# Stacked attention, MLP and normalisation layers over a batch of four

A Trainium2 kernel in raw Bass, and a series of changes to it. Each change is traced through the code, then its result is given.

Each engine runs its own instruction stream, and semaphores alone order the streams; `Tally` turns a stage's declared increments into the absolute counts that later stages wait for. In a small attention stage the tensor engine projects queries, keys and values into PSUM banks, and the scalar and vector engines drain them into `kT`, `q_res` and `v_two` or `v_four`. Scores go through masking, row maxima, exponentials, transposes and copies into `pT`, and `times_v` then multiplies them with the values. `_bank_uses` numbers the uses of the projection banks; `a_proj` counts the projections written and `a_pout` the ones drained. Buffers indexed by `b % 2` hold two batches, and waits on `a_scores`, `a_pv`, `a_max` or, for `oT`, `a_proj` guard their reuse.

## The inputs

The reference program's inputs, by name, type and shape:

~~~text
x: float32 [4, 256, 256]
ctx_2048: float32 [4, 256, 256]
mask_BxS2_ik0: int32 [4, 256]
mask_1x1xSxS2_fc1: float32 [1, 1, 256, 256]
mask_Bx1xSxS2_ff1: float32 [4, 1, 256, 256]
mask_Bx1xSxS2_ff0: float32 [4, 1, 256, 256]
L0_xattn_q_w: float32 [256, 256]
L0_xattn_q_b: float32 [256]
L0_xattn_kv_w: float32 [256, 512]
L0_xattn_kv_b: float32 [512]
L0_xattn_out_w: float32 [256, 256]
L0_xattn_out_b: float32 [256]
L0_xattn_postnorm_w: float32 [256]
L0_xattn_mlp_w1: float32 [256, 1024]
L0_xattn_mlp_b1: float32 [1024]
L0_xattn_mlp_w2: float32 [1024, 256]
L0_xattn_mlp_b2: float32 [256]
L1_xattn_ln1_scale: float32 [256]
L1_xattn_ln1_offset: float32 [256]
L1_xattn_wq1: float32 [256, 2048]
L1_xattn_bq1: float32 [2048]
L1_xattn_wk1: float32 [256, 2048]
L1_xattn_bk1: float32 [2048]
L1_xattn_wv1: float32 [256, 2048]
L1_xattn_bv1: float32 [2048]
L1_xattn_wo1: float32 [2048, 256]
L1_xattn_bo1: float32 [256]
L1_xattn_bias_k1: float32 [1, 1, 16, 128]
L1_xattn_bias_v1: float32 [1, 1, 16, 128]
L1_xattn_ln2_scale: float32 [256]
L1_xattn_ln2_offset: float32 [256]
L1_xattn_wq2: float32 [256, 2048]
L1_xattn_bq2: float32 [2048]
L1_xattn_wk2: float32 [256, 2048]
L1_xattn_bk2: float32 [2048]
L1_xattn_wv2: float32 [256, 2048]
L1_xattn_bv2: float32 [2048]
L1_xattn_wo2: float32 [2048, 256]
L1_xattn_bo2: float32 [256]
L1_xattn_bias_k2: float32 [1, 1, 16, 128]
L1_xattn_bias_v2: float32 [1, 1, 16, 128]
L1_xattn_ln_mlp_scale: float32 [256]
L1_xattn_ln_mlp_offset: float32 [256]
L1_xattn_w_fc1: float32 [256, 1024]
L1_xattn_b_fc1: float32 [1024]
L1_xattn_w_fc2: float32 [1024, 256]
L1_xattn_b_fc2: float32 [256]
L2_xattn_ln1_s: float32 [256]
L2_xattn_ln1_b: float32 [256]
L2_xattn_w_qkv: float32 [256, 768]
L2_xattn_b_qkv: float32 [768]
L2_xattn_w_ao: float32 [256, 256]
L2_xattn_b_ao: float32 [256]
L2_xattn_ln2_s: float32 [256]
L2_xattn_ln2_b: float32 [256]
L2_xattn_w_q: float32 [256, 256]
L2_xattn_b_q: float32 [256]
L2_xattn_w_kv: float32 [256, 512]
L2_xattn_b_kv: float32 [512]
L2_xattn_w_co: float32 [256, 256]
L2_xattn_b_co: float32 [256]
L2_xattn_ln3_s: float32 [256]
L2_xattn_ln3_b: float32 [256]
L2_xattn_w1: float32 [256, 1024]
L2_xattn_b1: float32 [1024]
L2_xattn_w2: float32 [1024, 256]
L2_xattn_b2: float32 [256]
L3_xattn_Wq: float32 [256, 256]
L3_xattn_bq: float32 [256]
L3_xattn_Wk: float32 [256, 64]
L3_xattn_bk: float32 [64]
L3_xattn_Wv: float32 [256, 64]
L3_xattn_bv: float32 [64]
L3_xattn_Wo: float32 [256, 256]
L3_xattn_bo: float32 [256]
L3_xattn_gamma: float32 [256]
L3_xattn_beta: float32 [256]
~~~

## The kernel

This version passes the check below. Parts that the changes do not touch are left out, as marked.

~~~python
from contextlib import ExitStack
import concourse.bass as bass
from concourse import mybir
ALU = mybir.AluOpType
ACT = mybir.ActivationFunctionType
AX = mybir.AxisListType
F32 = mybir.dt.float32
I32 = mybir.dt.int32
P = 128
B = 4
T = 256
D = 256
KT = D // P
QT = T // P
F = 4 * D
FT = F // P
QUAD = 4
PROBS = 8
TURNED = 12
BIG = -1.0e30
HIGHEST = 3.0e38
KQ_BANK = [2, 2, 3, 2]
V_BANK = [3, 4]
G1, H1 = 4, 4
K1 = T + 1
COLS = ["q0", "k0", "b10", "post", "ln1s", "ln1o", "ln2s", "ln2o", "lnms", "lnmo", "b11",
        "l2s1", "l2b1", "q2", "k2", "l2s2", "l2b2", "q2c", "k2c", "l2s3", "l2b3", "b12", "q3", "k3",
        "bq1", "bk1", "key1", "bq2", "bk2", "key2"]
WIDTHS = dict.fromkeys(COLS, KT) | dict.fromkeys(["b10", "b11", "b12"], FT) | {"k3": 1} | dict.fromkeys(
    ["bq1", "bk1", "key1", "bq2", "bk2", "key2"], G1 * H1)
ROWS = ["v0", "o0", "m0", "o1", "o2", "m1", "v2", "o2s", "v2c", "o2c", "m2", "v3", "o3", "gamma", "beta"]
COL_AT = {n: sum(WIDTHS[m] for m in COLS[:i]) for i, n in enumerate(COLS)}
NCOL = sum(WIDTHS.values())
class Tally:
    def __init__(self, base, per):
        self.base, self.per = {n: base.get(n, 1) for n in per}, per
    def at(self, name, turn, k=0):
        return turn * self.per[name] + (self.base[name] + k)
    def since(self, name, turn, k):
        return self.at(name, turn, max(k, 0))
class Small:
    def __init__(self, name, kv=KT, res=2, kinds="mult", scale=1.0, vrow="", orow="", w=0, self_kv=False,
# ... lines 43 to 53 left out
        self.vw = 256 if res == 2 else 64
        self.uses = self._bank_uses()
    def unit(self, u):
        b, n = divmod(u, self.units)
        i, n = divmod(n, QUAD * self.tile_vqs)
        half, n = divmod(n, QUAD * self.res)
        return b, i, half, n // QUAD, n % QUAD
    def pv_step(self, vq):
        return 2 * vq + 1 + self.lag + 2 if self.at_once == 2 else vq + self.lag + 1
    def tile_step(self, tile):
        return self.pv_step((tile + 1) * self.tile_vqs - 1)
    def y_step(self, b):
        return self.tile_step(2 * b + 1) + (2 if self.at_once == 2 else 1)
    def last_step(self):
        return self.y_step(B - 1) + 1
    def loads(self):
        return ["q"] + [f"k{i}" for i in range(2 if self.kv == 4 else 1)] + [f"v{i}" for i in range(self.kv // 2)]
    def projected(self, gs):
        b, s = divmod(gs, self.steps)
        at = [0, 1, 5] if self.at_once == 2 else range(len(self.loads()))
        return [(n, b + 1) for n, x in zip(self.loads(), at) if x == s and b + 1 < B]
    def _bank_uses(self):
        out = [(n, 0) for n in self.loads()]
        for gs in range(self.last_step() + 1):
            out += [("y", b) for b in range(B) if self.y_step(b) == gs]
            out += self.projected(gs)
        return out
    def use(self, what, b):
        return self.uses.index((what, b))
    def bank_of(self, m):
        n = len(self.loads())
        return [7, 2, 3, 4, 5][m] if m < n else 7
    def by_vector(self, u):
        return u % QUAD in self.vector_copies
    def copied(self, u):
        mine = sum(self.by_vector(x) == self.by_vector(u) for x in range(u + 1))
        return ("a_toutv" if self.by_vector(u) else "a_tout"), mine
SLOT = 32
SMALL = [
# ... lines 93 to 97 left out
def build(nc, a):
    ctx = ExitStack()
    with ctx:
        def sb(name, shape, dt=F32):
            return ctx.enter_context(nc.sbuf_tensor(name, shape, dt))
        sems = {}
        def sem(name):
            if name not in sems:
                sems[name] = ctx.enter_context(nc.semaphore(name))
            return sems[name]
        bank = [ctx.enter_context(nc.psum_tensor(f"bank{i}", [P, 512], F32)) for i in range(8)]
# ... lines 109 to 155 left out
        mv = sb("mv", [P, B * QT, 2])
        ms = sb("ms", [P, B * QT])
        rstd = sb("rstd", [P, B * QT])
        def col(name, i):
            return cols[:, COL_AT[name] + i:COL_AT[name] + i + 1]
        def row(name):
            return rows[:, ROWS.index(name), :]
        def row2(name):
            return rows[:, ROWS.index(name):ROWS.index(name) + 1, :].to_broadcast([P, QT, D])
        base = {}
        def stage(turns, per):
            t = Tally(base, per)
            for n, v in per.items():
                base[n] = base.get(n, 1) + turns * v
            return t
        def small_stage(c):
            units, tiles, copies = B * c.units, 2 * B, sum(c.by_vector(u) for u in range(B * c.units))
            return stage(1, dict(
                a_maskin0=32 if c.name in ("2c", "3") else 0, a_maskin1=32 if c.name in ("2c", "3") else 0, a_mask=1 if c.name == "2" else B,
                a_proj=len(c.uses), a_pout=len(c.uses), a_scores=units,
                a_masked=units if c.kinds == "mult" else 0, a_max=units, a_exp=units, a_t=units,
                a_tout=units - copies, a_toutv=copies, a_pv=B * c.vqs, a_inv=tiles, a_recip=tiles, a_rt=tiles,
                a_rout=tiles, a_oout=tiles, a_resid=B, a_yout=B))
        def norm_stage(kind):
            n, turned, final = int(kind != "raw"), int(kind != "last"), int(kind == "last")
            st = stage(1, dict(l_bn=B * n, l_aggr=B * n, l_mv=B * n, l_ms=int(kind == "rms"), l_eps=n, l_rstd=n,
                               l_z=B * n, l_t=B * turned, l_h=B // 2 * turned, l_hv=B // 2 * turned,
                               l_out=B * final, l_store=16 * B * final))
            st.per |= dict(l_bn=n, l_aggr=n, l_mv=n)
            return st
        def mlp_stage():
            return stage(B, dict(m_h=FT, m_gelu=FT, m_y=1, m_resid=1, m_out=1))
        def wide_stage():
            return stage(G1 * B, dict(b_proj=6, b_kq=4, b_v=2, b_scores=2 * H1, b_rmax=2 * H1, b_negmax=H1,
                                      b_exp=2 * H1, b_recip=H1, b_probs=H1, b_t=H1, b_tout=H1, b_pv=H1,
                                      b_oout=H1, b_y=1, b_yout=1))
        def group_stage():
            return stage(G1, dict(c_qkv=16, c_bv=16, c_o=32, c_key=1, c_keyout=1))
        def key_stage():
            return stage(1, dict(d_t=2, d_tout=1, d_tvout=1, d_y=B, d_yout=B))
        S = {}
# ... lines 197 to 215 left out
        def end(st, name, turns=B):
            return S[st].base[name] + turns * S[st].per[name]
        block = ctx.enter_context(nc.Block())
        @block.sync
        def _(sp):
            def load(dst, src, name):
                sp.dma_start(dst, src).then_inc(sem(name), 16)
            for name in sorted(base):
# ... lines 224 to 228 left out
            load(marks[4][:, :], a["marks4"], "s_first")
            load(ctxT[:, :, :, :], a["ctxT"].rearrange("b p k t -> p b k t"), "s_ctx")
            load(mask_i[:, :, :].rearrange("p b t -> p (b t)"), a["mask"].to_broadcast([P, B * T]), "s_mask")
            load(rows[:, 0:2, :].rearrange("p r d -> p (r d)"), a["rows"][:, 0:2 * D].to_broadcast([P, 2 * D]), "s_const")
            load(ident[:, :], a["ident"], "s_const")
            load(w_o[0][:, :, :], a["wo_0"], "s_const")
            load(x_rows[:, :, :], a["x"], "s_const")
            load(rows[:, 2:, :].rearrange("p r d -> p (r d)"), a["rows"][:, 2 * D:].to_broadcast([P, (len(ROWS) - 2) * D]), "s_rows")
            def mlp_weights(n):
                load(w_m1[:, :, :], a[f"w1_{n}"], "s_wm")
                load(w_m2[:, :, :], a[f"w2_{n}"], "s_wm")
            def mask_loads(c, before):
                st = S["a" + c.name]
                for b in range(B):
                    if b < 2:
                        sp.wait_ge(sem("a_max"), end(before, "a_max", 1))
                    else:
                        sp.wait_ge(sem("a_max"), st.at("a_max", 0, (b - 1) * c.units))
                    load(mask_m[:, b % 2, :], a["mask_" + c.name][b], f"a_maskin{b % 2}")
            mlp_weights(0)
            for j in (1, 2):
                gs, bs = S[f"g1{j}"], S[f"b1{j}"]
                for g in range(G1):
                    sp.wait_ge(sem("b_proj"), bs.at("b_proj", g * B))
                    load(g_qkv[:, :, :, :], a[f"g{j}"][g], "c_qkv")
                    sp.wait_ge(sem("b_v"), bs.at("b_v", g * B))
                    load(g_bv[:, :], a[f"gbv{j}"][g].to_broadcast([P, H1 * P]), "c_bv")
                    sp.wait_ge(sem("c_key"), gs.at("c_key", g))
                    load(g_o[:, :, :], a[f"go{j}"][g], "c_o")
                    load(g_key_v[:, :, :], a[f"gkey{j}"][g], "c_o")
                if j == 1:
                    sp.wait_ge(sem("m_y"), end("m0", "m_y"))
                    mlp_weights(1)
                    load(w_qkv[1][:, :, :, :], a["w_2"], "s_w1")
                    load(w_o[1][:, :, :], a["wo_2"], "s_w1")
                    sp.wait_ge(sem("a_yout"), end("a0", "a_yout", 1))
                    load(w_qkv[0][:, :, :, :], a["w_2c"], "s_w0")
# ... lines 266 to 279 left out
        def _(pe):
# ... lines 281 to 293 left out
            def attention(c):
                st = S["a" + c.name]
                w, wo = w_qkv[c.w], w_o[c.w]
                def keys(b, k, t):
                    src = hT if c.self_kv or t >= QT else ctxT
                    return src[:, b, k, t % QT * P:(t % QT + 1) * P]
                def project(what, b):
                    m = c.use(what, b)
                    out = bank[c.bank_of(m)]
                    if m >= len(c.loads()):
                        pe.wait_ge(sem("a_pout"), st.at("a_pout", 0, m))
                    if what == "q":
                        for i in range(KT):
# ... lines 307 to 319 left out
                    else:
                        for n in range(2):
                            for k in range(KT):
                                last = mm(out[:, n * T:n * T + c.vw], keys(b, k, 2 * int(what[1]) + n),
                                          w[:, 2, k, 0:c.vw], start=(k == 0), stop=(k == KT - 1))
                    last.then_inc(sem("a_proj"), 1)
                def scores(gs):
                    units = range(gs * c.at_once, (gs + 1) * c.at_once)
                    free = "a_masked" if c.kinds == "mult" else "a_max"
                    if units[-1] >= QUAD:
                        pe.wait_ge(sem(free), st.at(free, 0, units[-1] - QUAD + 1))
                    for part in range(QT // c.halves):
                        for u in units:
# ... lines 333 to 338 left out
                            if part == QT // c.halves - 1:
                                last.then_inc(sem("a_scores"), 1)
                def transposes(u):
                    pe.wait_ge(sem("a_exp"), st.at("a_exp", 0, u + 1))
                    if u >= 2:
                        name, count = c.copied(u - 2)
                        pe.wait_ge(sem(name), st.at(name, 0, count))
                    out = bank[4 + u % 2]
                    for n in range(4):
                        t, q = (n, 0) if c.kv == 4 else (n // 2, n % 2)
                        last = nc.tensor.transpose(out[:, n * P:(n + 1) * P],
                                                   probs[:, u % PROBS, q * T + t * P:q * T + (t + 1) * P], ident[:, :])
                    last.then_inc(sem("a_t"), 1)
                def times_v(vq):
                    for u in range(QUAD * vq, QUAD * (vq + 1)):
                        name, count = c.copied(u)
                        if u == QUAD * vq + 3 or c.by_vector(u) != c.by_vector(u + 1):
                            pe.wait_ge(sem(name), st.at(name, 0, count))
                    tile, first = divmod(vq, c.tile_vqs)
                    if first == 0 and tile > 0:
                        pe.wait_ge(sem("a_oout"), st.at("a_oout", 0, tile))
                    for t in range(c.kv):
                        for u in range(QUAD * vq, QUAD * (vq + 1)):
                            b, i, half, r, j = c.unit(u)
                            if c.res == 2:
                                v = v_two[:, b % 2, t, r, i * P + SLOT * j:i * P + SLOT * (j + 1)]
                            else:
                                v = v_four[:, b % 2, t, r, SLOT * (j % 2):SLOT * (j % 2 + 1)]
                            n = 2 * T // c.kv
                            last = mm(bank[6][SLOT * j:SLOT * (j + 1), half * P:half * P + n], v,
                                      pT[:, u % TURNED, t * n:(t + 1) * n], start=(r == 0 and t == 0),
                                      stop=(r == c.res - 1 and t == c.kv - 1), skip_group_check=True)
                    last.then_inc(sem("a_pv"), 1)
                def reciprocals(tile):
                    pe.wait_ge(sem("a_recip"), st.at("a_recip", 0, tile + 1))
                    for q in range(QT):
                        last = nc.tensor.transpose(bank[6][:, T + q * P:T + (q + 1) * P], recips[:, tile % 2, q, :],
                                                   ident[:, :])
                    last.then_inc(sem("a_rt"), 1)
                def outputs(b):
                    pe.wait_ge(sem("a_pout"), st.at("a_pout", 0, c.use("y", b)))
                    pe.wait_ge(sem("a_oout"), st.at("a_oout", 0, 2 * b + 2))
                    for q in range(QT):
                        for i in range(KT):
                            last = mm(bank[7][:, q * D:(q + 1) * D], oT[:, b % 2, i, q * P:(q + 1) * P], wo[:, i, :],
                                      start=(i == 0), stop=(i == KT - 1))
                    last.then_inc(sem("a_proj"), 1)
                for what in c.loads():
                    project(what, 0)
                for gs in range(c.last_step() + 1):
                    if gs < B * c.steps:
                        if gs % c.steps == 0:
                            n = c.use(c.loads()[-1], gs // c.steps) + 1
                            pe.wait_ge(sem("a_pout"), st.at("a_pout", 0, n))
                        scores(gs)
                    if gs == 0 and c.name == "0":
# ... lines 395 to 409 left out
            def mlp(n):
                st = S[f"m{n}"]
                pe.wait_ge(sem("s_wm"), 32 * (n + 1))
                for b in range(B):
                    for f in range(FT + 2):
                        if f < FT:
                            pe.wait_ge(sem("m_gelu"), st.since("m_gelu", b, f - 3))
                            for k in range(KT):
                                last = mm(bank[f % 4][:, 0:T], w_m1[:, k, f * P:(f + 1) * P],
                                          hT[:, b, k, :], start=(k == 0), stop=(k == KT - 1))
                            last.then_inc(sem("m_h"), 1)
                        if f >= 2:
                            if f == 2:
                                pe.wait_ge(sem("m_out"), st.at("m_out", b))
                            pe.wait_ge(sem("m_gelu"), st.at("m_gelu", b, f - 1))
                            for q in range(QT):
                                last = mm(bank[6 + q][:, 0:D], h1T[:, f - 2, q * P:(q + 1) * P],
                                          w_m2[:, f - 2, :], start=(f == 2), stop=(f == FT + 1))
                    last.then_inc(sem("m_y"), 1)
# ... lines 429 to 434 left out
                        def kq(h):
                            out = bank[KQ_BANK[h]]
                            if h == 0:
                                pe.wait_ge(sem("b_kq"), st.at("b_kq", u))
                            elif h == 1:
                                pe.wait_ge(sem("b_kq"), st.at("b_kq", u, 1))
                            elif h == 2:
                                pe.wait_ge(sem("b_v"), st.at("b_v", u, 1))
                            else:
                                pe.wait_ge(sem("b_kq"), st.at("b_kq", u, 2))
                            for k in range(KT):
                                mm(out[:, 0:T], g_qkv[:, 1, k, h * P:(h + 1) * P], ctxT[:, b, k, :],
                                   start=(k == 0), stop=(k == KT - 1))
                            for k in range(KT):
                                last = mm(out[:, T:2 * T], g_qkv[:, 0, k, h * P:(h + 1) * P], hT[:, b, k, :],
                                          start=(k == 0), stop=(k == KT - 1))
                            last.then_inc(sem("b_proj"), 1)
                        def values(t):
                            if t == 1:
                                pe.wait_ge(sem("b_tout"), st.at("b_tout", u))
                            for k in range(KT):
                                last = mm(bank[V_BANK[t]][:, :], ctxT[:, b, k, t * P:(t + 1) * P], g_qkv[:, 2, k, :],
                                          start=(k == 0), stop=(k == KT - 1))
                            last.then_inc(sem("b_proj"), 1)
                        def scores(h):
                            pe.wait_ge(sem("b_kq"), st.at("b_kq", u, h + 1))
                            for q in range(QT):
                                pe.wait_ge(sem("b_exp"), st.since("b_exp", u, 2 * (h - 1) + q + 1))
                                mm(bank[q][:, 0:K1], qT1[:, h % 2, q * P:(q + 1) * P], kT1[:, h % 2, :],
                                   start=True, stop=True).then_inc(sem("b_scores"), 1)
                        def transposes(h):
                            pe.wait_ge(sem("b_probs"), st.at("b_probs", u, h + 1))
                            pe.wait_ge(sem("b_tout"), st.at("b_tout", u, h))
                            if h == 0:
                                pe.wait_ge(sem("b_v"), st.at("b_v", u, 2))
                            for t in range(QT):
                                for q in range(QT):
                                    last = nc.tensor.transpose(bank[4][:, t * T + q * P:t * T + (q + 1) * P],
                                                               probs1[:, h % 2, q, t * P:(t + 1) * P], ident[:, :])
                            last.then_inc(sem("b_t"), 1)
                        def outputs(h):
                            if h == 0:
                                pe.wait_ge(sem("b_v"), st.at("b_v", u, 2))
                            pe.wait_ge(sem("b_tout"), st.at("b_tout", u, h + 1))
                            pe.wait_ge(sem("b_oout"), st.at("b_oout", u, h))
                            for t in range(QT):
                                last = mm(bank[6][:, 0:T], v1[:, t, h * P:(h + 1) * P], pT1[:, h % 2, t, :],
                                          start=(t == 0), stop=(t == QT - 1))
                            last.then_inc(sem("b_pv"), 1)
# ... lines 484 to 521 left out
            def learned_key(j):
                st = S[f"d1{j}"]
                pe.wait_ge(sem("c_keyout"), end(f"g1{j}", "c_keyout", G1))
                pe.wait_ge(sem("b_yout"), end(f"b1{j}", "b_yout", G1 * B))
                for q in range(B * QT):
                    last = nc.tensor.transpose(bank[4 + q // B][0:G1 * H1, q % B * P:(q % B + 1) * P],
# ... lines 528 to 562 left out
        def _(act):
            def norm(name, scale=None, offset=None):
                st = S[name]
                for b in range(0, B, 2):
                    act.wait_ge(sem("l_t"), st.at("l_t", 0, b + 1))
                    for k in range(KT):
                        last = nc.scalar.activation(hT[:, b, k, :], bank[b][:, k * T:(k + 1) * T], ACT.Identity,
                                                    bias=col(offset, k) if offset else 0.0,
                                                    scale=col(scale, k) if scale else 1.0)
                    last.then_inc(sem("l_h"), 1)
            def attention(c):
                st = S["a" + c.name]
                def keys(what, b):
                    m = c.use(what, b)
                    act.wait_ge(sem("a_proj"), st.at("a_proj", 0, m + 1))
                    if b >= 2:
                        act.wait_ge(sem("a_scores"), st.at("a_scores", 0, (b - 1) * c.units))
                    src = bank[c.bank_of(m)]
                    if c.kv == 4:
                        i = int(what[1])
                        last = nc.scalar.activation(kT[:, b % 2, i, :], src[:, :], ACT.Identity, bias=col(c.kcol, i))
                    else:
                        for i in range(c.ktiles):
                            last = nc.scalar.activation(kT[:, b % 2, i, 0:T], src[:, i * T:(i + 1) * T], ACT.Identity,
                                                        bias=col(c.kcol, i))
                    last.then_inc(sem("a_pout"), 1)
                def exps(u):
                    b, i, half, r, j = c.unit(u)
                    tile = 2 * b + i
                    act.wait_ge(sem("a_max"), st.at("a_max", 0, u + 1))
                    if tile >= 2 and u % (c.units // 2) == 0:
                        act.wait_ge(sem("a_recip"), st.at("a_recip", 0, tile - 1))
                    for q in ([half] if c.halves == 2 else range(QT)):
                        s = probs[:, u % PROBS, :] if c.halves == 2 else probs[:, u % PROBS, q * T:(q + 1) * T]
# ... lines 597 to 600 left out
                def turned(u):
                    act.wait_ge(sem("a_t"), st.at("a_t", 0, u + 1))
                    if u >= TURNED:
                        act.wait_ge(sem("a_pv"), st.at("a_pv", 0, (u - TURNED) // QUAD + 1))
                    nc.scalar.activation(pT[:, u % TURNED, :], bank[4 + u % 2][:, :], ACT.Copy).then_inc(sem("a_tout"), 1)
                for what in c.loads():
                    if what[0] == "k":
                        keys(what, 0)
                for gs in range(B * c.steps + c.lag):
# ... lines 610 to 612 left out
                    if gs >= c.lag:
                        for u in range((gs - c.lag) * c.at_once, (gs - c.lag + 1) * c.at_once):
                            if not c.by_vector(u):
                                turned(u)
                    for what, b in c.projected(gs):
                        if what[0] == "k":
                            keys(what, b)
            def mlp(n, gelu):
                st = S[f"m{n}"]
                for b in range(B):
                    act.wait_ge(sem("m_y"), st.at("m_y", b))
                    for f in range(FT):
                        act.wait_ge(sem("m_h"), st.at("m_h", b, f + 1))
                        nc.scalar.activation(h1T[:, f, :], bank[f % 4][:, 0:T], gelu,
                                             bias=col(f"b1{n}", f)).then_inc(sem("m_gelu"), 1)
            def wide(j):
                st = S[f"b1{j}"]
                scale = P ** -0.5
                for g in range(G1):
                    for b in range(B):
                        u = g * B + b
                        def kq(h):
                            act.wait_ge(sem("b_proj"), st.at("b_proj", u, [1, 4, 5, 6][h]))
                            act.wait_ge(sem("b_scores"), st.since("b_scores", u, 2 * (h - 1)))
                            src = bank[KQ_BANK[h]]
                            nc.scalar.activation(kT1[:, h % 2, 0:T], src[:, 0:T], ACT.Identity,
                                                 bias=cols[:, bass.ds(g * H1 + (COL_AT[f"bk{j}"] + h), 1)])
                            nc.scalar.activation(kT1[:, h % 2, T:K1], cols[:, bass.ds(g * H1 + (COL_AT[f"key{j}"] + h), 1)],
                                                 ACT.Copy)
                            nc.scalar.activation(qT1[:, h % 2, :], src[:, T:2 * T], ACT.Identity,
                                                 bias=cols[:, bass.ds(g * H1 + (COL_AT[f"bq{j}"] + h), 1)])\
                                .then_inc(sem("b_kq"), 1)
                        def exps(h):
                            act.wait_ge(sem("b_t"), st.since("b_t", u, h - 1))
                            act.wait_ge(sem("b_negmax"), st.at("b_negmax", u, h + 1))
                            for q in range(QT):
                                nc.scalar.activation(probs1[:, h % 2, q, :], bank[q][:, 0:K1], ACT.Exp,
                                                     bias=stats1[:, h % 2, 1, q:q + 1], scale=scale,
                                                     accum_out=stats1[:, h % 2, 2, q:q + 1]).then_inc(sem("b_exp"), 1)
                        def turned(h):
                            act.wait_ge(sem("b_t"), st.at("b_t", u, h + 1))
                            act.wait_ge(sem("b_pv"), st.since("b_pv", u, h - 1))
                            nc.scalar.activation(pT1[:, h % 2, :, :].rearrange("p t q -> p (t q)"), bank[4][:, :],
                                                 ACT.Copy).then_inc(sem("b_tout"), 1)
                        kq(0)
                        exps(0)
                        kq(1)
                        kq(2)
                        turned(0)
                        exps(1)
                        kq(3)
                        turned(1)
                        exps(2)
                        turned(2)
                        exps(3)
                        turned(3)
            def learned_key(j):
                st = S[f"d1{j}"]
                act.wait_ge(sem("d_t"), st.at("d_t", 0, 1))
                nc.scalar.activation(p_keyT[:, 0:2 * T], bank[4][0:G1 * H1, :], ACT.Copy).then_inc(sem("d_tout"), 1)
            act.wait_ge(sem("s_first"), 80)
            attention(SMALL[0])
            norm("l0", "post")
# ... lines 676 to 690 left out
        def plain_wait(dve):
            dve.sem_inc(sem("e_step"), 1)
        @block.vector
        def _(dve):
# ... lines 695 to 757 left out
            def attention(c, dst, norm_name):
                st = S["a" + c.name]
                def queries(b):
                    m = c.use("q", b)
                    dve.wait_ge(sem("a_proj"), st.at("a_proj", 0, m + 1))
                    if b >= 2:
                        dve.wait_ge(sem("a_scores"), st.at("a_scores", 0, (b - 1) * c.units))
                    src = bank[c.bank_of(m)]
                    for i in range(KT):
                        for r in range(c.res):
                            last = v.tensor_scalar(q_res[:, b % 2, i * c.res + r, :], src[:, i * T:(i + 1) * T],
                                                   col(c.qcol, i), marks[c.res][:, r:r + 1], ALU.add, ALU.mult)
                    last.then_inc(sem("a_pout"), 1)
                def values(what, b):
                    m = c.use(what, b)
                    dve.wait_ge(sem("a_proj"), st.at("a_proj", 0, m + 1))
                    if b >= 2:
                        dve.wait_ge(sem("a_pv"), st.at("a_pv", 0, (b - 1) * c.vqs))
                    t = 2 * int(what[1])
                    n, d = c.vw // SLOT, c.dh
                    to = v_two if c.res == 2 else v_four
                    src = bank[c.bank_of(m)][:, :].rearrange("p (t w) -> p t w", t=2)[:, :, 0:c.vw]
                    src = src.rearrange("p t (s r d) -> p t s r d", s=n, r=c.res)
                    add = row(c.vrow)[:, 0:c.vw].rearrange("p (s r d) -> p s r d", s=n, r=c.res)
                    for r in range(c.res):
                        for x in range(2):
                            out = to[:, b % 2, t + x, r, :].rearrange("p (s r d) -> p s r d", s=n, r=c.res)
                            last = v.tensor_tensor(out[:, :, r, :], src[:, x, :, r, :], add[:, :, r, :], ALU.add)
                    last.then_inc(sem("a_pout"), 1)
                def mask_for(b):
                    return mask_a[:, 0 if c.name == "2" else b % 2, :]
                def times_mask(u):
                    b = c.unit(u)[0]
                    dve.wait_ge(sem("a_scores"), st.at("a_scores", 0, u + 1))
                    if u >= PROBS:
                        dve.wait_ge(sem("a_t"), st.at("a_t", 0, u - PROBS + 1))
                    v.tensor_tensor(probs[:, u % PROBS, :], bank[u % QUAD][:, :],
                                    mask_m[:, 0 if c.name == "2" else b % 2, :], ALU.mult).then_inc(sem("a_masked"), 1)
                def maxima(u):
                    b = c.unit(u)[0]
                    if c.kinds == "mult":
                        dve.wait_ge(sem("a_masked"), st.at("a_masked", 0, u + 1))
                    else:
                        dve.wait_ge(sem("a_scores"), st.at("a_scores", 0, u + 1))
                        if u >= PROBS:
                            dve.wait_ge(sem("a_t"), st.at("a_t", 0, u - PROBS + 1))
# ... lines 804 to 811 left out
                def turned(u):
                    dve.wait_ge(sem("a_t"), st.at("a_t", 0, u + 1))
                    if u >= TURNED:
                        dve.wait_ge(sem("a_pv"), st.at("a_pv", 0, (u - TURNED) // QUAD + 1))
                    v.tensor_copy(pT[:, u % TURNED, :], bank[4 + u % 2][:, :]).then_inc(sem("a_toutv"), 1)
                def invert(tile):
                    n = 4 * c.res
                    dve.wait_ge(sem("a_exp"), st.at("a_exp", 0, (tile + 1) * c.units // 2))
                    v.reciprocal(recip[:, :, 0:n], sums[:, tile % 2, :, 0:n]).then_inc(sem("a_inv"), 1)
                    dve.wait_ge(sem("a_inv"), st.at("a_inv", 0, tile + 1))
# ... lines 822 to 828 left out
                def outputs(tile):
                    dve.wait_ge(sem("a_rt"), st.at("a_rt", 0, tile + 1))
                    v.tensor_copy(recipT[:, :], bank[6][:, T:2 * T]).then_inc(sem("a_rout"), 1)
                    if tile >= 4:
                        dve.wait_ge(sem("a_proj"), st.at("a_proj", 0, c.use("y", tile // 2 - 2) + 1))
                    dve.wait_ge(sem("a_rout"), st.at("a_rout", 0, tile + 1))
                    v.tensor_tensor(oT[:, tile // 2 % 2, tile % 2, :], bank[6][:, 0:T], recipT[:, :], ALU.mult)\
                        .then_inc(sem("a_oout"), 1)
                def add_outputs(b):
                    dve.wait_ge(sem("a_resid"), st.at("a_resid", 0, b + 1))
                    dve.wait_ge(sem("a_proj"), st.at("a_proj", 0, c.use("y", b) + 1))
                    yb = dst[:, b * QT:(b + 1) * QT, :]
                    v.tensor_tensor(yb, bank[7][:, :].rearrange("p (q d) -> p q d", q=QT), yb, ALU.add)\
                        .then_inc(sem("a_yout"), 1)
                    dve.wait_ge(sem("a_yout"), st.at("a_yout", 0, b + 1))
                    dve.sem_inc(sem("a_pout"), 1)
                    row_stats(norm_name, b, dst)
# ... lines 846 to 851 left out
                for gs in range(c.last_step() + 1):
# ... lines 853 to 855 left out
                    if gs < B * c.steps:
                        if gs % c.steps == 0:
                            b = gs // c.steps
                            dve.wait_ge(sem("a_mask"), st.at("a_mask", 0, 1 if c.name == "2" else b + 1))
                        units = range(gs * c.at_once, (gs + 1) * c.at_once)
                        if c.kinds == "mult":
# ... lines 862 to 864 left out
                            maxima(u)
                    if 0 <= gs - c.lag < B * c.steps:
                        for u in range((gs - c.lag) * c.at_once, (gs - c.lag + 1) * c.at_once):
                            if c.by_vector(u):
                                turned(u)
                    for tile in range(2 * B):
                        if (tile + 1) * c.steps // 2 == gs:
                            invert(tile)
                    for b in range(B):
                        if c.y_step(b) == gs:
                            add_outputs(b)
                    for what, b in c.projected(gs):
                        if what == "q":
                            queries(b)
                        elif what[0] == "v":
                            values(what, b)
            def mlp(n, norm_name=None):
                st = S[f"m{n}"]
                for b in range(B):
                    xs = x_rows[:, bass.ds(b * QT, QT), :]
                    v.tensor_tensor(xs, xs, row2(f"m{n}"), ALU.add).then_inc(sem("m_resid"), 1)
                    dve.wait_ge(sem("m_resid"), st.at("m_resid", b, 1))
                    dve.wait_ge(sem("m_y"), st.at("m_y", b, 1))
                    for q in range(QT):
                        xq = x_rows[:, b * QT + q, :]
                        last = v.tensor_tensor(xq, bank[6 + q][:, 0:D], xq, ALU.add)
                    last.then_inc(sem("m_out"), 1)
                    if norm_name:
                        dve.wait_ge(sem("m_out"), st.at("m_out", b, 1))
                        row_stats(norm_name, b, x_rows)
            def wide(j):
                gs, st = S[f"g1{j}"], S[f"b1{j}"]
                v.memset(key_out[:, :], 0.0).then_inc(sem("e_bias"), 1)
                for q in range(B * QT):
                    last = v.tensor_tensor(x_rows[:, q, :], x_rows[:, q, :], row(f"o{j}"), ALU.add)
                last.then_inc(sem("e_bias"), 1)
                dve.wait_ge(sem("e_bias"), 2 * j)
# ... lines 902 to 905 left out
                        def values(t):
                            dve.wait_ge(sem("b_proj"), st.at("b_proj", u, 2 + t))
                            dve.wait_ge(sem("b_pv"), st.at("b_pv", u))
                            dve.wait_ge(sem("c_bv"), gs.at("c_bv", g, 16))
                            v.tensor_tensor(v1[:, t, :], bank[V_BANK[t]][:, :], g_bv[:, :], ALU.add).then_inc(sem("b_v"), 1)
                        def maxima(h):
                            for q in range(QT):
                                dve.wait_ge(sem("b_scores"), st.at("b_scores", u, 2 * h + q + 1))
                                v.tensor_reduce(stats1[:, h % 2, 0, q:q + 1], bank[q][:, 0:K1], AX.X,
                                                ALU.max).then_inc(sem("b_rmax"), 1)
                            dve.wait_ge(sem("b_rmax"), st.at("b_rmax", u, 2 * h + 2))
                            v.tensor_scalar(stats1[:, h % 2, 1, :], stats1[:, h % 2, 0, :], -scale, None,
                                            ALU.mult).then_inc(sem("b_negmax"), 1)
# ... lines 919 to 930 left out
                        def outputs(h):
                            dve.wait_ge(sem("b_pv"), st.at("b_pv", u, h + 1))
                            if h == 0:
                                dve.wait_ge(sem("b_y"), st.at("b_y", u))
                            v.tensor_copy(oT1[:, h, :], bank[6][:, 0:T]).then_inc(sem("b_oout"), 1)
# ... lines 936 to 957 left out
            def learned_key(j, norm_name):
                st = S[f"d1{j}"]
                dve.wait_ge(sem("d_t"), st.at("d_t", 0, 2))
                v.tensor_copy(p_keyT[:, 2 * T:4 * T], bank[5][0:G1 * H1, :]).then_inc(sem("d_tvout"), 1)
                for b in range(B):
                    dve.wait_ge(sem("d_y"), st.at("d_y", 0, b + 1))
# ... lines 964 to 982 left out
            norm("l22", "ln", x_rows, 1e-5, "l2s2", "l2b2")
            attention(SMALL[2], x_rows, "l23")
            norm("l23", "ln", x_rows, 1e-5, "l2s3", "l2b3")
            mlp(2)
            norm("l3t", "raw", x_rows)
            attention(SMALL[3], x_rows, "l3")
            last_norm("l3", 1e-6)
        @block.gpsimd
        def _(pool):
            nc.gpsimd.memset(half[:, :], -0.5).then_inc(sem("s_half"), 1)
            pool.wait_ge(sem("s_half"), 1)
            nc.gpsimd.memset(v_two[:, :, :, :, :], 0.0)
            nc.gpsimd.memset(v_four[:, :, :, :, :], 0.0).then_inc(sem("s_zero"), 1)
            def additive(c, b):
                st = S["a" + c.name]
                if c.name == "2":
                    pool.wait_ge(sem("s_m2"), 16)
                else:
                    pool.wait_ge(sem(f"a_maskin{b % 2}"), st.at(f"a_maskin{b % 2}", 0, 16 * (b // 2 + 1)))
                    if b >= 2:
                        pool.wait_ge(sem("a_max"), st.at("a_max", 0, (b - 1) * c.units))
                to, of = mask_a[:, b % 2, :], mask_m[:, b % 2, :]
                if c.kinds == "mult":
                    ins = nc.gpsimd.tensor_scalar(to, of, -1.0, 10000.0 / c.scale, ALU.add, ALU.mult)
                else:
                    ins = nc.gpsimd.tensor_scalar(to, of, 1.0 / c.scale, 0.0, ALU.mult, ALU.add)
                ins.then_inc(sem("a_mask"), 1)
            def residual(c, b, dst, after, count):
                st = S["a" + c.name]
                if after:
                    pool.wait_ge(sem(after), count)
                nc.gpsimd.tensor_tensor(dst[:, b * QT:(b + 1) * QT, :], x_rows[:, b * QT:(b + 1) * QT, :], row2(c.orow),
                                        ALU.add).then_inc(sem("a_resid"), 1)
            def power(name):
                st = S[name]
                pool.wait_ge(sem("l_eps"), st.at("l_eps", 0, 1))
                nc.gpsimd.tensor_tensor(rstd[:, :], ms[:, :], half[:, :], ALU.pow).then_inc(sem("l_rstd"), 1)
            pool.wait_ge(sem("s_mask"), 16)
            nc.gpsimd.memset(mask_a[:, :, T:2 * T], 0.0)
            for b in range(B):
                if b >= 2:
                    pool.wait_ge(sem("a_max"), S["a0"].at("a_max", 0, (b - 1) * SMALL[0].units))
                nc.gpsimd.tensor_scalar(mask_a[:, b % 2, 0:T], mask_i[:, b, :], 0.0, BIG, ALU.is_equal, ALU.mult)\
                    .then_inc(sem("a_mask"), 1)
                if b == 0:
                    pool.wait_ge(sem("s_const"), 64)
                residual(SMALL[0], b, y_rows, None, 0)
            for name in ("l0", "l11", "l12", "l1m", "l21"):
# ... lines 1031 to 1043 left out
def _layouts(i):
    import numpy as np
    def tiles(w):
        return w.reshape(w.shape[0] // P, P, w.shape[1]).transpose(1, 0, 2)
    def turned(x):
        return x.reshape(B, T, KT, P).transpose(0, 3, 2, 1)
    def vec(v):
        return v.reshape(-1, P).T
    def qkv(q, k, v):
        return np.stack([tiles(q), tiles(k), tiles(v)], 1)
# ... lines 1054 to 1059 left out
    o["marks2"] = np.tile(np.repeat(np.eye(2, dtype=np.float32), 16, 0), (4, 1))
    o["marks4"] = np.tile(np.repeat(np.eye(4, dtype=np.float32), 8, 0), (4, 1))
    o["mask"] = np.asarray(i["mask_BxS2_ik0"]).reshape(1, B * T)
    def rows2(m):
        return m.reshape(-1, QT, P, T).transpose(0, 2, 1, 3).reshape(-1, P, QT * T)
# ... lines 1065 to 1111 left out
def kernel(**inputs):
# ... lines 1113 to 1116 left out
    for name, v in _layouts(inputs).items():
        arrays[f"in_{name}"] = v
        a[name] = nc.dram_tensor(f"in_{name}", v.shape, mybir.dt.from_np(v.dtype), kind="ExternalInput").ap()
    a["out"] = nc.dram_tensor("out_dram", (B, P, QT, D), F32, kind="ExternalOutput").ap()
# ... lines 1121 to 1124 left out
~~~

## The check

Each version is built for the chip and then run in the instruction-level simulator with its race detector on. The run must end, and the outputs must be finite and agree with the reference within bounds. A version can fail by a data race (a PSUM bank conflict among them), a semaphore race, a deadlock, NaN or inf, wrong values, a read of memory that it has not written, or a refusal by the build. The simulator fills memory that was never written with NaN and refuses most reads of bytes that still belong to an earlier tile.

## Change 1, to the kernel above

~~~diff
--- before.py
+++ after.py
@@ -355,6 +355,8 @@
                         if u == QUAD * vq + 3 or c.by_vector(u) != c.by_vector(u + 1):
                             pe.wait_ge(sem(name), st.at(name, 0, count))
                     tile, first = divmod(vq, c.tile_vqs)
+                    if vq % c.vqs == 0:
+                        pe.wait_ge(sem("a_pout"), st.at("a_pout", 0, c.use(c.loads()[-1], vq // c.vqs) + 1))
                     if first == 0 and tile > 0:
                         pe.wait_ge(sem("a_oout"), st.at("a_oout", 0, tile))
                     for t in range(c.kv):
~~~

The change makes `times_v` wait on `a_pout`, at the first `vq` of each batch, for the count of that batch's last value projection. Two things are to be checked: whether `a_pout` can reach that count without any `a_pv` or copy that comes after this wait in engine order, and whether that count covers every write of `v_two` or `v_four` which the matmuls then read.

Before the first `scores(gs)` of a batch, `attention` on the tensor engine computes `n = c.use(c.loads()[-1], gs // c.steps) + 1` and waits for `st.at("a_pout", 0, n)`. With `vq // c.vqs` as the batch, the added line waits for that same count on that same engine. `times_v` stands behind its batch's scores: it waits for the copies named by `c.copied(u)`, a copy needs `a_t`, the transpose needs `a_exp`, the exponential needs `a_max`, and the maximum follows `a_scores`. No printed line lowers `a_pout`, so the count is already there and nothing issued later is needed.

In `values` the increment hangs on the last of `2 * c.res` additions. `project` with `m >= len(c.loads())` waits for `m` drains before it writes, and `outputs` waits likewise for `c.use("y", b)`. The first batch's loads have separate banks, and their count takes in all of them. An index plus one therefore means that every use up to it is drained, `v0` included where `v1` is last. The memsets count on `s_zero`, which the diff leaves alone, and no earlier wait is removed.

Verdict: it passes the check.

Result: the version passed the check.

## Change 2, to the kernel above

~~~diff
--- before.py
+++ after.py
@@ -171,7 +171,7 @@
         def small_stage(c):
             units, tiles, copies = B * c.units, 2 * B, sum(c.by_vector(u) for u in range(B * c.units))
             return stage(1, dict(
-                a_maskin0=32 if c.name in ("2c", "3") else 0, a_maskin1=32 if c.name in ("2c", "3") else 0, a_mask=1 if c.name == "2" else B,
+                a_maskin=16 * B if c.name in ("2c", "3") else 0, a_mask=1 if c.name == "2" else B,
                 a_proj=len(c.uses), a_pout=len(c.uses), a_scores=units,
                 a_masked=units if c.kinds == "mult" else 0, a_max=units, a_exp=units, a_t=units,
                 a_tout=units - copies, a_toutv=copies, a_pv=B * c.vqs, a_inv=tiles, a_recip=tiles, a_rt=tiles,
@@ -244,7 +244,7 @@
                         sp.wait_ge(sem("a_max"), end(before, "a_max", 1))
                     else:
                         sp.wait_ge(sem("a_max"), st.at("a_max", 0, (b - 1) * c.units))
-                    load(mask_m[:, b % 2, :], a["mask_" + c.name][b], f"a_maskin{b % 2}")
+                    load(mask_m[:, b % 2, :], a["mask_" + c.name][b], "a_maskin")
             mlp_weights(0)
             for j in (1, 2):
                 gs, bs = S[f"g1{j}"], S[f"b1{j}"]
@@ -998,7 +998,7 @@
                 if c.name == "2":
                     pool.wait_ge(sem("s_m2"), 16)
                 else:
-                    pool.wait_ge(sem(f"a_maskin{b % 2}"), st.at(f"a_maskin{b % 2}", 0, 16 * (b // 2 + 1)))
+                    pool.wait_ge(sem("a_maskin"), st.at("a_maskin", 0, 16 * (b + 1)))
                     if b >= 2:
                         pool.wait_ge(sem("a_max"), st.at("a_max", 0, (b - 1) * c.units))
                 to, of = mask_a[:, b % 2, :], mask_m[:, b % 2, :]
~~~

The change replaces the semaphores `a_maskin0` and `a_maskin1` with one, `a_maskin`, for which `additive` waits at `16 * (b + 1)`. Two things are to be checked: whether the total declared in `small_stage` equals what `mask_loads` adds in each stage, and whether each count that `additive` waits for can be reached only when the load of its own half of `mask_m` has landed.

`mask_loads` issues one load per batch, B = 4, and `load` adds 16 for each, which makes 64 per stage. `small_stage` now declares `16 * B`, also 64, for "2c" and "3", and 0 for the other stages. The total agrees, so the base of the later stage is right.

For `b` = 0 and `b` = 1, `mask_loads` waits for the same count, `end(before, "a_max", 1)`, and nothing stands between the two loads. Both can be in flight together, one into `mask_m[:, 0, :]` and one into `mask_m[:, 1, :]`, and both now raise `a_maskin`. `additive(c, 0)` waits for 16 above the base.

The Trainium skill's page "DMA: Bandwidth & Descriptors" says that a transfer's 16 increments come from engines finishing independently, and that early completions of a second transfer on the same semaphore fill the count of the first. Twelve from load 0 and four from load 1 satisfy the wait. The gpsimd `tensor_scalar` then reads half 0 of `mask_m` before its mask is complete: the first wait on `a_maskin` does not identify its load.

Verdict: it fails with a semaphore race.

Result: the version failed with a semaphore race.

~~~text
SemaphoreRace: Pool (I-18488) waits for semaphore $104 a_maskin >= 17, which can be met by SP (I-196) (incremented it to 17) and also by SP (I-198) (incremented it to 33): on hardware the wait may pass after either.
~~~

## Change 3, to the kernel above

~~~diff
--- before.py
+++ after.py
@@ -172,7 +172,7 @@
             units, tiles, copies = B * c.units, 2 * B, sum(c.by_vector(u) for u in range(B * c.units))
             return stage(1, dict(
                 a_maskin0=32 if c.name in ("2c", "3") else 0, a_maskin1=32 if c.name in ("2c", "3") else 0, a_mask=1 if c.name == "2" else B,
-                a_proj=len(c.uses), a_pout=len(c.uses), a_scores=units,
+                a_proj=len(c.uses), a_kout=sum(w[0] == "k" for w, _ in c.uses), a_pout=sum(w[0] != "k" for w, _ in c.uses), a_scores=units,
                 a_masked=units if c.kinds == "mult" else 0, a_max=units, a_exp=units, a_t=units,
                 a_tout=units - copies, a_toutv=copies, a_pv=B * c.vqs, a_inv=tiles, a_recip=tiles, a_rt=tiles,
                 a_rout=tiles, a_oout=tiles, a_resid=B, a_yout=B))
~~~

The change adds an `a_kout` entry to `small_stage` that counts key uses and leaves those uses out of the `a_pout` entry. Two things are to be checked: whether the `a_pout` entry equals the increments that `keys`, `queries`, `values` and `add_outputs` make in a stage, so that later bases are right, and whether the `a_kout` entry agrees with what raises and awaits that semaphore.

In `keys` the last line is still `last.then_inc(sem("a_pout"), 1)`, and `queries`, `values` and `add_outputs` raise `a_pout` too, so a stage adds `len(c.uses)`. The entry now leaves out the key uses, B = 4 times one or two key loads: 4 or 8 per stage. The first small stage has a right base, and its waits use full indices from `c.use`. `stage` then advances the base by too little, so the next small stage counts from a base 4 or 8 too low.

`a_kout` is raised and awaited by no printed line; its entry advances a base of its own, and `a_proj` keeps the full count.

In that next stage the projections of batch 0 have `m < len(c.loads())` and skip the `a_pout` wait. Before `scores(0)` the tensor engine waits for 3 or 5 above the low base, which old increments meet with at most one of the new drains done. `scores(0)` has no other wait in the printed lines, since `units[-1]` is below `QUAD`. `queries(0)` waits only for `a_proj`, so its writes of `q_res` are unordered against the score matmuls reading it.

Verdict: it fails with a data race.

Result: the version failed with a data race.

~~~text
RaceCondition: Single-core race (core 0)
WRITE(q_res) without proper synchronization with prior op READ(q_res) which is PE instruction #3597, but this WRITE is only synchronized with PE instructions through #3588.
Prior Instruction I-5786 :  PE Matmult wait:S[a_pout]>=20 out=[dt.float32@bank0_set:[[512, 128], [1, 256]]] in=[dt.float32@kT_set:[[2048, 32], [1, 256]], dt.float32@q_res_set:[[4096, 32], [1, 128]]] start_tensor_calc=True stop_tensor_calc=True tile_size=(32, 128) tile_position=(0, 0) 
[cut]
~~~
